# A change to a kernel

A Trainium2 kernel in raw Bass. Each change is traced through the code before it is run; then its result is given, and at the end why.

## The inputs

From the reference program:

~~~python
kernel_name = 'mk_seq_postln_d1_jaxref_r8_b0e0e8'
~~~

The reference program's inputs, by name, type and shape:

~~~text
L0_attn_x: float32 [16, 256, 256]
L0_attn_Wu: float32 [256, 256]
L0_attn_bu: float32 [256]
L0_attn_Wv: float32 [256, 256]
L0_attn_bv: float32 [256]
L0_attn_Wg1: float32 [64, 256]
L0_attn_bg1: float32 [64]
L0_attn_Wg2: float32 [256, 64]
L0_attn_bg2: float32 [256]
L0_attn_conv_w: float32 [256, 1, 3]
L0_attn_conv_b: float32 [256]
L0_ffn_w_gate_up: float32 [2048, 256]
L0_ffn_w_proj: float32 [256, 1024]
~~~

## The kernel

This version passes the check below. Parts that the changes do not touch are left out, as marked.

~~~python
from contextlib import ExitStack
import concourse.bass as bass
from concourse import mybir
ALU = mybir.AluOpType
ACT = mybir.ActivationFunctionType
AX_X = mybir.AxisListType.X
F32 = mybir.dt.float32
F32R = mybir.dt.float32r
BF16 = mybir.dt.bfloat16
F16 = mybir.dt.float16
P = 128
LN_EPS = 1e-5
RMS_EPS = 2.0 ** -23
GROUP = 64
ROUND = 1.5 * 2.0 ** 23
def linear_attention_ternary_ffn(nc, x, Wu, bu, Wv, bv, Wg1, bg1, Wg2, bg2, conv_w, conv_b,
                                 w_gate_up, w_proj, out):
    batches, L, D = x.shape
    R = Wu.shape[0]
    DH = Wg1.shape[0]
    H = w_proj.shape[1]
    UB = 2
    UT = UB * L
    UNITS = batches // UB
    KD, KR, KH = D // P, R // P, H // P
    TT = UT // P
    QP = 4
    QB = KH // QP
    PP = 2
    QCOL = 2 * QB * D
    QG = QCOL // GROUP
# ... lines 32 to 35 left out
    with ExitStack() as ctx:
        def sb(name, shape, dt=F32):
            return ctx.enter_context(nc.sbuf_tensor(name, shape, dt))
        def sem(name):
            return ctx.enter_context(nc.semaphore(name))
# ... lines 41 to 51 left out
        bg1_sb = sb("bg1_sb", [P, 1])
        warm = sb("warm", [P, 1])
        zero_bias = sb("zero_bias", [P, 1])
        cw_sb = sb("cw_sb", [P, KD, 3])
        cw_mid = sb("cw_mid", [P, KD])
        cb_sb = sb("cb_sb", [P, KD])
        wuT_hi, wuT_lo = sb("wuT_hi", [P, KD, R], F32R), sb("wuT_lo", [P, KD, R], F32R)
        wvT_hi, wvT_lo = sb("wvT_hi", [P, KD, R], F32R), sb("wvT_lo", [P, KD, R], F32R)
        wg1T_hi, wg1T_lo = sb("wg1T_hi", [P, KD, P], F32R), sb("wg1T_lo", [P, KD, P], F32R)
        wg2T_hi, wg2T_lo = sb("wg2T_hi", [P, KR, P], F32R), sb("wg2T_lo", [P, KR, P], F32R)
        wgu_nat = sb("wgu_nat", [P, QP, 2 * QB, D])
        wp_nat = sb("wp_nat", [P, PP, H])
        w_bf = sb("w_bf", [P, QP + PP, QCOL], BF16)
        w_t = sb("w_t", [P, QP + PP, QCOL], BF16)
        w_sum = sb("w_sum", [P, QG])
        w_scale = sb("w_scale", [P, QP + PP, QG], BF16)
        w_rscale = sb("w_rscale", [P, QP + PP, QG])
        wguT = sb("wguT", [P, KD, 2 * H], BF16)
        wpT = sb("wpT", [P, KH, D], BF16)
        top = sb("top", [P, 4])
        alpha = sb("alpha", [P, 1])
        alpha_eps = sb("alpha_eps", [P, 1])
        x_tok = sb("x_tok", [P, 2, TT, D])
        xT = sb("xT", [P, KD, UT])
        xT_hi, xT_lo = sb("xT_hi", [P, KD, UT], F32R), sb("xT_lo", [P, KD, UT], F32R)
        convT = sb("convT", [P, KD, UT])
        h1 = sb("h1", [P, UT])
        h1_parts = sb("h1_parts", [P, UT], F32R)
        gateT = sb("gateT", [P, KR, UT])
        ugT = sb("ugT", [P, KR, UT])
        vgT = sb("vgT", [P, KR, UT])
        cumT = sb("cumT", [P, KR, UT])
        goT = sb("goT", [P, KR, UT])
        goT_hi, goT_lo = sb("goT_hi", [P, KR, UT], F32R), sb("goT_lo", [P, KR, UT], F32R)
        yT = sb("yT", [P, KD, UT])
        stats1, mom1 = sb("stats1", [P, TT, 6]), sb("mom1", [P, 4, TT])
        veps1, rstd1, shift1 = sb("veps1", [P, TT]), sb("rstd1", [P, TT]), sb("shift1", [P, TT])
        x1_tok = sb("x1_tok", [P, 2, TT, D])
        x1T_hi, x1T_lo = sb("x1T_hi", [P, KD, UT], F16), sb("x1T_lo", [P, KD, UT], F16)
        silu = sb("silu", [P, 3, UT])
        hT = sb("hT", [P, 3, UT])
        hT_hi, hT_lo = sb("hT_hi", [P, KH, UT], F16), sb("hT_lo", [P, KH, UT], F16)
        SQ = 4
        sq = sb("sq", [P, SQ, UT])
        sq_sum = sb("sq_sum", [P, UT])
        sq_hi, sq_lo = sb("sq_hi", [P, UT], F16), sb("sq_lo", [P, UT], F16)
        rms_base, rms_inv = sb("rms_base", [P, TT]), sb("rms_inv", [P, TT])
        z = sb("z", [P, TT, D])
        stats2, mom2 = sb("stats2", [P, TT, 6]), sb("mom2", [P, 4, TT])
        veps2, rstd2, shift2 = sb("veps2", [P, TT]), sb("rstd2", [P, TT]), sb("shift2", [P, TT])
        out_tok = sb("out_tok", [P, TT, D])
        ps_attn = ctx.enter_context(nc.psum_tensor("ps_attn", [P, 2, UT], F32))
        ps_gu = ctx.enter_context(nc.psum_tensor("ps_gu", [P, 2, 2, UT], F32))
        ps_down = ctx.enter_context(nc.psum_tensor("ps_down", [P, TT, D], F32))
        gu_pairs = [ps_gu[:, 0], ps_gu[:, 1], ps_down[:].rearrange("p (s a) d -> p s (a d)", s=2)]
        ps_ytok = ps_gu[:, 0].rearrange("p a b -> p (a b)").rearrange("p (t d) -> p t d", d=D)
        ps_x1T = ps_attn
        w_pairs = [gu_pairs[n] for n in (1, 2, 1, 0, 0, 2)]
        ps_ss = ps_gu[:, 1, 0, 0:2 * TT].rearrange("p (t e) -> p t e", e=2)
        ident_zero, ident_ready = sem("ident_zero"), sem("ident_ready")
        consts_dve, restart_ready, bias_ready = sem("consts_dve"), sem("restart_ready"), sem("bias_ready")
        x_in = [sem("x_in_even"), sem("x_in_odd")]
        bg1_in, bg2_in, table_warm = sem("bg1_in"), sem("bg2_in"), sem("table_warm")
        w_small_in, wu_in, wv_in, wg_in, proj_in = (sem(n) for n in ("w_small_in", "wu_in", "wv_in", "wg_in", "proj_in"))
        gu_in = [sem(f"gu_in{q}") for q in range(QP)]
        wa_turned, wa_hi, wa_lo = sem("wa_turned"), sem("wa_hi"), sem("wa_lo")
        w_chain = sem("w_chain")
        w_cast, w_scales, w_divided, w_ternary, w_scaled, w_diff, w_turned, w_evac = (
            [sem(f"{n}{q}") for q in range(QP + PP)]
            for n in ("w_cast", "w_scales", "w_divided", "w_ternary", "w_scaled", "w_diff", "w_turned", "w_evac"))
        scale_top, scale_all, alpha_ready = sem("scale_top"), sem("scale_all"), sem("alpha_ready")
        x_turned, x_copied, x_hi, x_lo = sem("x_turned"), sem("x_copied"), sem("x_hi"), sem("x_lo")
        conv_mid, conv_tap, tap_product = sem("conv_mid"), sem("conv_tap"), sem("tap_product")
        h1_mm, h1_relu, h1_hi, h1_lo = sem("h1_mm"), sem("h1_relu"), sem("h1_hi"), sem("h1_lo")
        gate_mm, gate_tanh, gate_ready = sem("gate_mm"), sem("gate_tanh"), sem("gate_ready")
        u_mm, ug_made, cum_made = sem("u_mm"), sem("ug_made"), sem("cum_made")
        v_mm, vg_made, go_made = sem("v_mm"), sem("vg_made"), sem("go_made")
        go_hi, go_lo_first, go_lo_second = sem("go_hi"), sem("go_lo_first"), sem("go_lo_second")
        uv_mm, y_made, y_turned = sem("uv_mm"), sem("y_made"), sem("y_turned")
        bn1_stats, bn1_mom, bn1_veps = sem("bn1_stats"), sem("bn1_mom"), sem("bn1_veps")
        bn1_rstd, bn1_shift, x1_norm = sem("bn1_rstd"), sem("bn1_shift"), sem("x1_norm")
        x1_turned, x1_hi, x1_lo = sem("x1_turned"), sem("x1_hi"), sem("x1_lo")
        gu_mm, silu_made, h_made, h_hi, h_lo = (sem(n) for n in ("gu_mm", "silu_made", "h_made", "h_hi", "h_lo"))
        sq_made, sq_added, sqs_hi, sqs_lo = sem("sq_made"), sem("sq_added"), sem("sqs_hi"), sem("sqs_lo")
        ss_mm, down_mm, rms_based, rms_ready = sem("ss_mm"), sem("down_mm"), sem("rms_based"), sem("rms_ready")
        z_made, bn2_stats, bn2_mom, bn2_veps = sem("z_made"), sem("bn2_stats"), sem("bn2_mom"), sem("bn2_veps")
        bn2_rstd, bn2_shift, out_norm = sem("bn2_rstd"), sem("bn2_shift"), sem("out_norm")
        last_norm = sem("last_norm")
        out_free = sem("out_free")
        def turned(bank, at):
            return bank[:, at:at + 2 * P].rearrange("p (k r) -> p k r", k=KD)
        wa_parts = [[((wg1T_hi, wg1T_lo), turned(ps_gu[:, 1, 0], 0)), ((wg2T_hi, wg2T_lo), turned(ps_gu[:, 1, 0], 2 * P))],
                    [((wuT_hi, wuT_lo), ps_gu[:, 0, 0].rearrange("p (k r) -> p k r", k=KD))],
                    [((wvT_hi, wvT_lo), ps_gu[:, 0, 1].rearrange("p (k r) -> p k r", k=KD))]]
        def before(k):
            return k - 3 if k >= 3 else max(m for m in range(KH) if m % 3 == k % 3) - KH
        def tap_slices(tap):
            return (slice(1, L), slice(0, L - 1)) if tap == 0 else (slice(0, L - 1), slice(1, L))
        def later(u):
            return not isinstance(u, int) or u > 0
        block = ctx.enter_context(nc.Block())
        @block.sync
        def _(sp):
            def load_x(j, c):
                u = 2 * j + c
                if not isinstance(u, int) or u >= 2:
                    sp.wait_ge(x_turned, KD * (u - 1))
                sp.dma_start(x_tok[:, c % 2], x_units[u]).then_inc(x_in[c % 2], 16)
            def store(j, c):
                u = 2 * j + c
                sp.wait_ge(out_norm, TT * (u + 1))
                sp.dma_start(out_units[u], out_tok[:]).then_inc(out_free, 16)
            load_x(0, 0)
            sp.dma_start(wg1_nat[0:DH, :], Wg1).then_inc(wg_in, 16)
            sp.dma_start(wg1_nat[DH:P, :], Wg1).then_inc(wg_in, 16)
# ... lines 167 to 188 left out
        def _(pool):
# ... lines 190 to 205 left out
            def per_group(t, q):
                return t[:, q].unsqueeze(2).to_broadcast([P, QG, GROUP])
            def divide_by_scale(q):
                pool.wait_ge(w_scales[q], 1)
                nc.gpsimd.tensor_tensor(w_t[:, q].rearrange("p (g e) -> p g e", e=GROUP),
                                        w_bf[:, q].rearrange("p (g e) -> p g e", e=GROUP),
                                        per_group(w_rscale, q), ALU.mult).then_inc(w_divided[q], 1)
            def scale_ternary(q):
                pool.wait_ge(w_ternary[q], 1)
                t = w_t[:, q].rearrange("p (g e) -> p g e", e=GROUP)
                nc.gpsimd.tensor_tensor(t, t, per_group(w_scale, q), ALU.mult).then_inc(w_scaled[q], 1)
            def difference(q):
                pool.wait_ge(w_scaled[q], 1)
                nc.gpsimd.tensor_tensor(w_t[:, q], w_t[:, q], w_bf[:, q], ALU.subtract).then_inc(w_diff[q], 1)
            def ln1_root(j, c):
                pool.wait_ge(bn1_veps, 2 * j + c + 1)
                nc.gpsimd.tensor_tensor(rstd1[:], veps1[:], minus_half[:], ALU.pow).then_inc(bn1_rstd, 1)
            def ln2_root(j, c):
                pool.wait_ge(bn2_veps, 2 * j + c + 1)
                nc.gpsimd.tensor_tensor(rstd2[:], veps2[:], minus_half[:], ALU.pow).then_inc(bn2_rstd, 1)
            def rms_root(j, c):
                pool.wait_ge(rms_based, 2 * j + c + 1)
                nc.gpsimd.tensor_tensor(rms_inv[:], rms_base[:], minus_half[:], ALU.pow).then_inc(rms_ready, 1)
            def add_square(j, c, k):
                u = 2 * j + c
                pool.wait_ge(sq_made, KH * u + k + 1)
                if k > 1:
                    pool.wait_ge(sq_added, (KH - 1) * u + k - 1)
                elif later(u):
                    pool.wait_ge(sqs_lo, u)
                first = sq[:, 0] if k == 1 else sq_sum[:]
                nc.gpsimd.tensor_tensor(sq_sum[:], first, sq[:, k % SQ], ALU.add).then_inc(sq_added, 1)
            def split_go(j, c):
                u = 2 * j + c
                pool.wait_ge(go_hi, KR * (u + 1))
                if later(u):
                    pool.wait_ge(uv_mm, KD * u)
                nc.gpsimd.tensor_tensor(goT_lo[:, 1], goT[:, 1], goT_hi[:, 1].bitcast(F32),
                                        ALU.subtract).then_inc(go_lo_second, 1)
            def add_taps():
                for n, tap in enumerate((0, 2)):
                    to, of = tap_slices(tap)
                    for k in range(KD):
                        if n == 0:
                            pool.wait_ge(conv_mid, k + 1)
                        else:
                            pool.wait_ge(conv_tap, k + 1)
                        pool.wait_ge(tap_product, n * KD + k + 1)
                        acc = convT[:, k].rearrange("p (b l) -> p b l", b=UB)[:, :, to]
                        product = sq[:, n * KD + k].rearrange("p (b l) -> p b l", b=UB)[:, :, of]
                        nc.gpsimd.tensor_tensor(acc, acc, product, ALU.add).then_inc(conv_tap, 1)
            def first_part(j, c):
                if later(2 * j + c):
                    ln2_root(j, c - 1)
                add_square(j, c, 1)
            def second_part(j, c, attn=True):
                add_square(j, c, 2)
                if attn:
                    split_go(j, c + 1)
                add_square(j, c, 3)
                for k in range(4, KH - 1):
                    add_square(j, c, k)
                if attn:
                    ln1_root(j, c + 1)
                add_square(j, c, KH - 1)
                rms_root(j, c)
            pool.wait_ge(consts_dve, 4)
            divide_by_scale(0)
            scale_ternary(0)
            divide_by_scale(1)
            add_taps()
            scale_ternary(1)
            divide_by_scale(4)
            ln1_root(0, 0)
            scale_ternary(4)
            divide_by_scale(2)
            pool.wait_ge(scale_top, 1)
            nc.gpsimd.partition_all_reduce(top[:, 1:2], top[:, 0:1], P, bass.bass_isa.ReduceOp.max).then_inc(scale_all, 1)
            divide_by_scale(3)
            scale_ternary(2)
            divide_by_scale(5)
            scale_ternary(3)
            scale_ternary(5)
            difference(5)
            first_part(0, 0)
            with pool.Fori(0, UNITS // 2 - 1) as j:
                for c in range(2):
                    second_part(j, c)
                    first_part(j, c + 1)
            second_part(0, UNITS - 2)
            first_part(0, UNITS - 1)
            second_part(0, UNITS - 1, attn=False)
            ln2_root(0, UNITS - 1)
        @block.scalar
        def _(act):
            act.dma_start(wu_nat[:], Wu.rearrange("(c p) d -> p c d", p=P)).then_inc(wu_in, 16)
            act.dma_start(wv_nat[:], Wv.rearrange("(c p) d -> p c d", p=P)).then_inc(wv_in, 16)
            nc.scalar.activation(warm[:], nc.const_aps.tensor(0.0, (P, 1), F32), ACT.Silu).then_inc(table_warm, 1)
            def round_weights(n):
                act.wait_ge(wa_turned, n + 1)
                for dst, src in wa_parts[n]:
                    nc.scalar.activation(dst[0][:], src, ACT.Copy).then_inc(wa_hi, 1)
            def cast_weights(q):
                src = wgu_nat[:, q].rearrange("p b d -> p (b d)") if q < QP else wp_nat[:, q - QP]
                if q < QP:
                    act.wait_ge(gu_in[q], 32)
                else:
                    act.wait_ge(proj_in, 16)
                nc.scalar.activation(w_bf[:, q], src, ACT.Copy).then_inc(w_cast[q], 1)
            def evacuate_gate_up(q):
                act.wait_ge(w_turned[q], 1)
                for k in range(KD):
                    src = w_pairs[q][:, k].rearrange("p (s m) -> p s m", s=2)
                    dst = wguT[:, k].rearrange("p (s q m) -> p s q m", s=2, q=QP)[:, :, q]
                    nc.scalar.activation(dst, src, ACT.Copy).then_inc(w_evac[q], 1)
            def evacuate_proj(q):
                act.wait_ge(w_turned[QP + q], 1)
                nc.scalar.activation(wpT[:, :, q * P:(q + 1) * P], w_pairs[QP + q].rearrange("p a (k m) -> p (a k) m", m=P),
                                     ACT.Copy).then_inc(w_evac[QP + q], 1)
            def copy_x(j, c):
                u = 2 * j + c
                if later(u):
                    act.wait_ge(x_lo, KD * u)
                    act.wait_ge(conv_tap, 2 * KD * u)
                for k in range(KD):
                    act.wait_ge(x_turned, KD * u + k + 1)
                    nc.scalar.activation(xT[:, k], ps_attn[:, k], ACT.Copy).then_inc(x_copied, 1)
            def round_x(j, c):
                u = 2 * j + c
                if later(u):
                    act.wait_ge(v_mm, KR * u)
                for k in range(KD):
                    act.wait_ge(x_copied, KD * u + k + 1)
                    nc.scalar.activation(xT_hi[:, k], xT[:, k], ACT.Copy).then_inc(x_hi, 1)
            def conv_middle(j, c):
                u = 2 * j + c
                if later(u):
                    act.wait_ge(y_made, KD * u)
                else:
                    act.wait_ge(bias_ready, 2)
                for k in range(KD):
                    nc.scalar.activation(convT[:, k], xT[:, k], ACT.Identity, bias=cb_sb[:, k:k + 1],
                                         scale=cw_mid[:, k:k + 1]).then_inc(conv_mid, 1)
            def tap_products():
                for n, tap in enumerate((0, 2)):
                    for k in range(KD):
                        nc.scalar.activation(sq[:, n * KD + k], xT[:, k], ACT.Identity, bias=zero_bias[:, 0:1],
                                             scale=cw_sb[:, k, tap:tap + 1]).then_inc(tap_product, 1)
            def relu_h1(j, c):
                u = 2 * j + c
                act.wait_ge(h1_mm, u + 1)
                if later(u):
                    act.wait_ge(h1_lo, u)
                nc.scalar.activation(h1[:], ps_attn[:, 0], ACT.Relu, bias=bg1_sb[:, 0:1]).then_inc(h1_relu, 1)
                act.wait_ge(h1_relu, u + 1)
                if later(u):
                    act.wait_ge(gate_mm, KR * u)
                nc.scalar.activation(h1_parts[:], h1[:], ACT.Copy).then_inc(h1_hi, 1)
            def tanh_gates(j, c):
                u = 2 * j + c
                if later(u):
                    act.wait_ge(vg_made, KR * u)
                for m in range(KR):
                    act.wait_ge(gate_mm, KR * u + m + 1)
                    nc.scalar.activation(gateT[:, m], ps_attn[:, m], ACT.Tanh, bias=bg2_half[:, m:m + 1],
                                         scale=0.5).then_inc(gate_tanh, 1)
            def round_go(j, c):
                u = 2 * j + c
                if later(u):
                    act.wait_ge(uv_mm, KD * u)
                for m in range(KR):
                    act.wait_ge(go_made, KR * u + m + 1)
                    nc.scalar.activation(goT_hi[:, m], goT[:, m], ACT.Copy).then_inc(go_hi, 1)
            def normalize1(j, c):
                u = 2 * j + c
                act.wait_ge(bn1_shift, u + 1)
                for t in range(TT):
                    nc.scalar.activation(x1_tok[:, c % 2, t], ps_ytok[:, t], ACT.Identity, bias=shift1[:, t:t + 1],
                                         scale=rstd1[:, t:t + 1]).then_inc(x1_norm, 1)
            def round_x1(j, c):
                u = 2 * j + c
                if later(u):
                    act.wait_ge(gu_mm, KH * u)
                for k in range(KD):
                    act.wait_ge(x1_turned, KD * u + k + 1)
                    nc.scalar.activation(x1T_hi[:, k], ps_x1T[:, k], ACT.Copy).then_inc(x1_hi, 1)
            def silu_gate(j, c, k):
                u = 2 * j + c
                act.wait_ge(gu_mm, KH * u + k + 1)
                if k >= 3 or later(u):
                    act.wait_ge(h_made, KH * u + before(k) + 1)
                nc.scalar.activation(silu[:, k % 3], gu_pairs[k % 3][:, 0], ACT.Silu).then_inc(silu_made, 1)
            def round_h(j, c, k):
                u = 2 * j + c
                act.wait_ge(h_made, KH * u + k + 1)
                if k == 0 and later(u):
                    act.wait_ge(down_mm, TT * u)
                nc.scalar.activation(hT_hi[:, k], hT[:, k % 3], ACT.Copy).then_inc(h_hi, 1)
                if k >= SQ:
                    act.wait_ge(sq_added, (KH - 1) * u + max(1, k - SQ))
                elif k == 0 and later(u):
                    act.wait_ge(sq_added, (KH - 1) * u)
                nc.scalar.activation(sq[:, k % SQ], hT[:, k % 3], ACT.Square, scale=2.0 ** -9).then_inc(sq_made, 1)
            def round_square_sum(j, c):
                u = 2 * j + c
                act.wait_ge(sq_added, (KH - 1) * (u + 1))
                nc.scalar.activation(sq_hi[:], sq_sum[:], ACT.Copy).then_inc(sqs_hi, 1)
            def normalize2(j, c, tiles=TT):
                u = 2 * j + c
                act.wait_ge(bn2_shift, u + 1)
                act.wait_ge(out_free, 16 * (u + 1))
                for t in range(tiles):
                    nc.scalar.activation(out_tok[:, t], z[:, t], ACT.Identity, bias=shift2[:, t:t + 1],
                                         scale=rstd2[:, t:t + 1]).then_inc(out_norm, 1)
            def first_part(j, c, attn=True):
                if attn:
                    relu_h1(j, c + 1)
                silu_gate(j, c, 0)
                silu_gate(j, c, 1)
                if attn:
                    tanh_gates(j, c + 1)
                round_h(j, c, 0)
                silu_gate(j, c, 2)
                round_h(j, c, 1)
                if attn and later(2 * j + c):
                    normalize2(j, c - 1)
            def second_part(j, c, attn=True, ahead=True):
                round_h(j, c, 2)
                silu_gate(j, c, 3)
                silu_gate(j, c, 4)
                if attn:
                    round_go(j, c + 1)
                round_h(j, c, 3)
                silu_gate(j, c, 5)
                round_h(j, c, 4)
                silu_gate(j, c, 6)
                round_h(j, c, 5)
                if attn:
                    round_h(j, c, 6)
                    silu_gate(j, c, 7)
                else:
                    silu_gate(j, c, 7)
                    round_h(j, c, 6)
                round_h(j, c, 7)
                if ahead:
                    copy_x(j, c + 2)
                    round_x(j, c + 2)
                if attn:
                    normalize1(j, c + 1)
                round_square_sum(j, c)
                if not attn:
                    normalize2(j, c - 1)
                if attn:
                    round_x1(j, c + 1)
                if ahead:
                    conv_middle(j, c + 2)
# ... lines 462 to 506 left out
        def _(dve):
# ... lines 508 to 513 left out
            def split_weights(n):
                dve.wait_ge(wa_hi, (2, 3, 4)[n])
                for dst, src in wa_parts[n]:
                    nc.vector.tensor_tensor(dst[1][:], src, dst[0][:].bitcast(F32), ALU.subtract).then_inc(wa_lo, 1)
            def half_gate_bias():
                dve.wait_ge(bg2_in, 16)
                nc.vector.tensor_scalar(bg2_half[:], bg2_sb[:], 0.5, None, ALU.mult).then_inc(bias_ready, 1)
            def middle_tap():
                dve.wait_ge(w_small_in, 16 * 4)
                nc.vector.tensor_scalar(cw_mid[:], cw_sb[:, :, 1], 1.0, None, ALU.add).then_inc(bias_ready, 1)
            chained = [0]
            def link(instruction):
                chained[0] += 1
                instruction.then_inc(w_chain, 1)
                dve.wait_ge(w_chain, chained[0])
            def group_scales(q):
                dve.wait_ge(w_cast[q], 1)
                w = w_bf[:, q].rearrange("p (g e) -> p g e", e=GROUP)
                link(nc.vector.tensor_reduce(w_sum[:], w, AX_X, ALU.add, apply_absolute_value=True))
                link(nc.vector.tensor_scalar(w_scale[:, q], w_sum[:], 1.0 / GROUP, 1e-8, ALU.mult, ALU.max))
                nc.vector.reciprocal(w_rscale[:, q], w_scale[:, q]).then_inc(w_scales[q], 1)
            def ternary(q, divided=False):
                w = w_bf[:, q].rearrange("p (g e) -> p g e", e=GROUP)
                t = w_t[:, q].rearrange("p (g e) -> p g e", e=GROUP)
                if divided:
                    dve.wait_ge(w_divided[q], 1)
                else:
                    dve.wait_ge(w_scales[q], 1)
                    link(nc.vector.tensor_tensor(t, w, w_rscale[:, q].unsqueeze(2).to_broadcast([P, QG, GROUP]), ALU.mult))
                link(nc.vector.tensor_scalar(w_t[:, q], w_t[:, q], -1.0, 1.0, ALU.max, ALU.min))
                nc.vector.tensor_scalar(w_t[:, q], w_t[:, q], ROUND, ROUND, ALU.add, ALU.subtract).then_inc(w_ternary[q], 1)
            def difference(q):
                dve.wait_ge(w_scaled[q], 1)
                nc.vector.tensor_tensor(w_t[:, q], w_t[:, q], w_bf[:, q], ALU.subtract).then_inc(w_diff[q], 1)
            def hidden_scale():
                dve.wait_ge(scale_all, 1)
                link(nc.vector.tensor_tensor(top[:, 2:3], top[:, 1:2], top[:, 1:2], ALU.mult))
                link(nc.vector.reciprocal(top[:, 3:4], top[:, 2:3]))
                link(nc.vector.tensor_scalar(alpha[:], top[:, 3:4], 2.0 ** 15 / (2 * D) ** 2, None, ALU.mult))
                link(nc.vector.tensor_tensor(top[:, 2:3], alpha[:], alpha[:], ALU.mult))
                nc.vector.tensor_scalar(alpha_eps[:], top[:, 2:3], RMS_EPS, None, ALU.mult).then_inc(alpha_ready, 1)
                dve.wait_ge(alpha_ready, 1)
            def split_x(j, c):
                u = 2 * j + c
                if later(u):
                    dve.wait_ge(v_mm, KR * u)
                for k in range(KD):
                    dve.wait_ge(x_hi, KD * u + k + 1)
                    nc.vector.tensor_tensor(xT_lo[:, k], xT[:, k], xT_hi[:, k].bitcast(F32),
                                            ALU.subtract).then_inc(x_lo, 1)
            def conv_taps(j, c, tap):
                u = 2 * j + c
                to, of = tap_slices(tap)
                if tap == 0:
                    dve.wait_ge(conv_mid, KD * (u + 1))
                else:
                    dve.wait_ge(conv_tap, KD * (2 * u + 1))
                for k in range(KD):
                    acc = convT[:, k].rearrange("p (b l) -> p b l", b=UB)[:, :, to]
                    src = xT[:, k].rearrange("p (b l) -> p b l", b=UB)[:, :, of]
                    nc.vector.scalar_tensor_tensor(acc, src, cw_sb[:, k, tap:tap + 1], acc, ALU.mult,
                                                   ALU.add).then_inc(conv_tap, 1)
            def split_h1(j, c):
                u = 2 * j + c
                dve.wait_ge(h1_hi, u + 1)
                nc.vector.tensor_tensor(h1_parts[DH:P, :], h1[DH:P, :], h1_parts[DH:P, :].bitcast(F32),
                                        ALU.subtract).then_inc(h1_lo, 1)
            def gates(j, c):
                u = 2 * j + c
                dve.wait_ge(gate_tanh, KR * (u + 1))
                nc.vector.tensor_scalar(gateT[:], gateT[:], 1.0, None, ALU.add).then_inc(gate_ready, 1)
            def gate_u(j, c):
                u = 2 * j + c
                dve.wait_ge(gate_ready, u + 1)
                for m in range(KR):
                    dve.wait_ge(u_mm, KR * u + m + 1)
                    nc.vector.scalar_tensor_tensor(ugT[:, m], ps_attn[:, m], bu_sb[:, m:m + 1], gateT[:, m],
                                                   ALU.add, ALU.mult).then_inc(ug_made, 1)
                dve.wait_ge(ug_made, KR * (u + 1))
                nc.vector.tensor_tensor_scan(cumT[:].rearrange("p m t -> p (m t)"), restart[:],
                                             ugT[:].rearrange("p m t -> p (m t)"), 0.0, ALU.mult,
                                             ALU.add).then_inc(cum_made, 1)
            def gate_v(j, c):
                u = 2 * j + c
                dve.wait_ge(cum_made, u + 1)
                if later(u):
                    dve.wait_ge(go_lo_second, u)
                for m in range(KR):
                    dve.wait_ge(v_mm, KR * u + m + 1)
                    nc.vector.scalar_tensor_tensor(vgT[:, m], ps_attn[:, m], bv_sb[:, m:m + 1], gateT[:, m],
                                                   ALU.add, ALU.mult).then_inc(vg_made, 1)
                for m in range(KR):
                    dve.wait_ge(vg_made, KR * u + m + 1)
                    nc.vector.tensor_tensor(goT[:, m], cumT[:, m], vgT[:, m], ALU.mult).then_inc(go_made, 1)
            def split_go(j, c, whole=False):
                u = 2 * j + c
                dve.wait_ge(go_hi, KR * u + 1)
                if later(u):
                    dve.wait_ge(uv_mm, KD * u)
                nc.vector.tensor_tensor(goT_lo[:, 0], goT[:, 0], goT_hi[:, 0].bitcast(F32),
                                        ALU.subtract).then_inc(go_lo_first, 1)
                if whole:
                    dve.wait_ge(go_hi, KR * u + 2)
                    nc.vector.tensor_tensor(goT_lo[:, 1], goT[:, 1], goT_hi[:, 1].bitcast(F32),
                                            ALU.subtract).then_inc(go_lo_second, 1)
            def add_conv(j, c):
                u = 2 * j + c
                dve.wait_ge(conv_tap, 2 * KD * (u + 1))
                if later(u):
                    dve.wait_ge(y_turned, 2 * u)
                for k in range(KD):
                    dve.wait_ge(uv_mm, KD * u + k + 1)
                    nc.vector.scalar_tensor_tensor(yT[:, k], ps_attn[:, k], 0.25, convT[:, k], ALU.mult,
                                                   ALU.add).then_inc(y_made, 1)
            def moments(stats, mom, veps, mom_made, veps_made, u):
                nc.vector.tensor_tensor(mom[:, 0], stats[:, :, 1], stats[:, :, 4], ALU.add)
                nc.vector.tensor_tensor(mom[:, 1], stats[:, :, 1], stats[:, :, 4], ALU.subtract).then_inc(mom_made, 1)
                nc.vector.scalar_tensor_tensor(mom[:, 2], stats[:, :, 2], D * LN_EPS, stats[:, :, 5], ALU.add, ALU.add)
                dve.wait_ge(mom_made, 2 * u + 1)
                nc.vector.scalar_tensor_tensor(mom[:, 3], mom[:, 1], 0.25, mom[:, 1], ALU.mult,
                                               ALU.mult).then_inc(mom_made, 1)
                dve.wait_ge(mom_made, 2 * u + 2)
                nc.vector.scalar_tensor_tensor(veps[:], mom[:, 2], 1.0 / D, mom[:, 3], ALU.mult,
                                               ALU.add).then_inc(veps_made, 1)
            def stats_y(j, c):
                u = 2 * j + c
                if later(u):
                    dve.wait_ge(x1_norm, TT * u)
                for t in range(TT):
                    if t % 2 == 0:
                        dve.wait_ge(y_turned, 2 * u + t // 2 + 1)
                    nc.vector.bn_stats(stats1[:, t], ps_ytok[:, t]).then_inc(bn1_stats, 1)
                dve.wait_ge(bn1_stats, TT * (u + 1))
                moments(stats1, mom1, veps1, bn1_mom, bn1_veps, u)
            def shift_y(j, c):
                dve.wait_ge(bn1_rstd, 2 * j + c + 1)
                nc.vector.scalar_tensor_tensor(shift1[:], mom1[:, 0], -0.5, rstd1[:], ALU.mult,
                                               ALU.mult).then_inc(bn1_shift, 1)
            def split_x1(j, c):
                u = 2 * j + c
                if later(u):
                    dve.wait_ge(gu_mm, KH * u)
                for k in range(KD):
                    dve.wait_ge(x1_hi, KD * u + k + 1)
                    nc.vector.tensor_tensor(x1T_lo[:, k], ps_x1T[:, k], x1T_hi[:, k], ALU.subtract).then_inc(x1_lo, 1)
            def make_h(j, c, k):
                u = 2 * j + c
                dve.wait_ge(silu_made, KH * u + k + 1)
                if k >= 3 or later(u):
                    dve.wait_ge(sq_made, KH * u + before(k) + 1)
                    dve.wait_ge(h_lo, KH * u + before(k) + 1)
                nc.vector.scalar_tensor_tensor(hT[:, k % 3], gu_pairs[k % 3][:, 1], alpha[:, 0:1], silu[:, k % 3],
                                               ALU.mult, ALU.mult).then_inc(h_made, 1)
            def split_h(j, c, k):
                u = 2 * j + c
                dve.wait_ge(h_hi, KH * u + k + 1)
                if k == 0 and later(u):
                    dve.wait_ge(down_mm, TT * u)
                nc.vector.tensor_tensor(hT_lo[:, k], hT[:, k % 3], hT_hi[:, k], ALU.subtract).then_inc(h_lo, 1)
            def split_square_sum(j, c):
                u = 2 * j + c
                dve.wait_ge(sqs_hi, u + 1)
                nc.vector.tensor_tensor(sq_lo[:], sq_sum[:], sq_hi[:], ALU.subtract).then_inc(sqs_lo, 1)
            def rms_under_root(j, c):
                dve.wait_ge(ss_mm, 2 * j + c + 1)
                nc.vector.tensor_scalar(rms_base[:], ps_ss[:, :, 0], 2.0 ** 18 / H, alpha_eps[:, 0:1], ALU.mult,
                                        ALU.add).then_inc(rms_based, 1)
            def add_ffn(j, c, tiles=range(TT)):
                u = 2 * j + c
                dve.wait_ge(rms_ready, u + 1)
                for t in tiles:
                    dve.wait_ge(down_mm, TT * u + (3 if t < TT // 2 else TT))
                    nc.vector.scalar_tensor_tensor(z[:, t], ps_down[:, t], rms_inv[:, t:t + 1], x1_tok[:, c % 2, t],
                                                   ALU.mult, ALU.add).then_inc(z_made, 1)
            def stats_z(j, c, tiles=range(TT)):
                u = 2 * j + c
                for t in tiles:
                    dve.wait_ge(z_made, TT * u + t + 1)
                    nc.vector.bn_stats(stats2[:, t], z[:, t]).then_inc(bn2_stats, 1)
            def moments_z(j, c):
                u = 2 * j + c
                dve.wait_ge(bn2_stats, TT * (u + 1))
                moments(stats2, mom2, veps2, bn2_mom, bn2_veps, u)
            def shift_z(j, c):
                dve.wait_ge(bn2_rstd, 2 * j + c + 1)
                nc.vector.scalar_tensor_tensor(shift2[:], mom2[:, 0], -0.5, rstd2[:], ALU.mult,
                                               ALU.mult).then_inc(bn2_shift, 1)
            def first_part(j, c, attn=True):
                previous = later(2 * j + c)
                if previous:
                    add_ffn(j, c - 1)
                if attn:
                    split_h1(j, c + 1)
                    conv_taps(j, c + 1, 2)
                make_h(j, c, 0)
                if previous:
                    stats_z(j, c - 1)
                    moments_z(j, c - 1)
                make_h(j, c, 1)
                if attn:
                    gates(j, c + 1)
                split_h(j, c, 0)
                if previous:
                    shift_z(j, c - 1)
                make_h(j, c, 2)
                if attn:
                    gate_u(j, c + 1)
                split_h(j, c, 1)
            def second_part(j, c, attn=True, ahead=True):
                split_h(j, c, 2)
                make_h(j, c, 3)
                if attn:
                    gate_v(j, c + 1)
                make_h(j, c, 4)
                if attn:
                    split_go(j, c + 1)
                split_h(j, c, 3)
                make_h(j, c, 5)
                split_h(j, c, 4)
                make_h(j, c, 6)
                if attn:
                    add_conv(j, c + 1)
                split_h(j, c, 5)
                if attn:
                    split_h(j, c, 6)
                    make_h(j, c, 7)
                    stats_y(j, c + 1)
                else:
                    make_h(j, c, 7)
                    split_h(j, c, 6)
                split_h(j, c, 7)
                if attn:
                    shift_y(j, c + 1)
                if ahead:
                    split_x(j, c + 2)
                split_square_sum(j, c)
                if attn:
                    split_x1(j, c + 1)
                rms_under_root(j, c)
                if ahead:
                    conv_taps(j, c + 2, 0)
            split_x(0, 0)
            split_weights(0)
            split_weights(1)
            group_scales(0)
            split_h1(0, 0)
            half_gate_bias()
            ternary(0, divided=True)
            group_scales(1)
            split_weights(2)
            gates(0, 0)
            middle_tap()
            difference(0)
            gate_u(0, 0)
            gate_v(0, 0)
            ternary(1, divided=True)
            split_go(0, 0, whole=True)
            group_scales(4)
            add_conv(0, 0)
            difference(1)
            stats_y(0, 0)
            ternary(4, divided=True)
            shift_y(0, 0)
            split_x(0, 1)
            group_scales(2)
            split_x1(0, 0)
            group_scales(3)
            for q in range(QP):
                dve.wait_ge(w_scales[q], 1)
            nc.vector.tensor_reduce(top[:, 0:1], w_scale[:, 0:QP].rearrange("p q g -> p (q g)"), AX_X,
                                    ALU.max).then_inc(scale_top, 1)
            hidden_scale()
            difference(4)
            ternary(2, divided=True)
            make_h(0, 0, 0)
            split_h1(0, 1)
            group_scales(5)
            ternary(3, divided=True)
            difference(2)
            make_h(0, 0, 1)
            ternary(5, divided=True)
            gates(0, 1)
            make_h(0, 0, 2)
            difference(3)
            gate_u(0, 1)
            conv_taps(0, 1, 0)
            conv_taps(0, 1, 2)
            split_h(0, 0, 0)
            split_h(0, 0, 1)
            with dve.Fori(0, UNITS // 2 - 1) as j:
                for c in range(2):
                    second_part(j, c)
                    first_part(j, c + 1)
            second_part(0, UNITS - 2, ahead=False)
            first_part(0, UNITS - 1, attn=False)
            second_part(0, UNITS - 1, attn=False, ahead=False)
            dve.wait_ge(out_norm, TT * (UNITS - 1))
            for tiles in (range(TT // 2), range(TT // 2, TT)):
                add_ffn(0, UNITS - 1, tiles)
                stats_z(0, UNITS - 1, tiles)
            moments_z(0, UNITS - 1)
            shift_z(0, UNITS - 1)
            dve.wait_ge(bn2_shift, UNITS)
            dve.wait_ge(out_free, 16 * UNITS)
            for t in range(TT // 2, TT):
                nc.vector.tensor_scalar(out_tok[:, t], z[:, t], rstd2[:, t:t + 1], shift2[:, t:t + 1], ALU.mult,
                                        ALU.add).then_inc(last_norm, 1)
        @block.tensor
        def _(pe):
            def turn_attn_weights():
                pe.wait_ge(wg_in, 64)
                for k in range(KD):
                    nc.tensor.transpose(ps_gu[:, 1, 0, k * P:(k + 1) * P], wg1_nat[:, k * P:(k + 1) * P], ident[:])
                for m in range(KR):
                    last = nc.tensor.transpose(ps_gu[:, 1, 0, (2 + m) * P:(3 + m) * P],
                                               wg2_nat[:, m].rearrange("p e h -> p (e h)"), ident[:])
                last.then_inc(wa_turned, 1)
                for n, (loaded, nat) in enumerate(((wu_in, wu_nat), (wv_in, wv_nat))):
                    pe.wait_ge(loaded, 16)
                    for k in range(KD):
                        for m in range(KR):
                            last = nc.tensor.transpose(ps_gu[:, 0, n, k * R + m * P:k * R + (m + 1) * P],
                                                       nat[:, m, k * P:(k + 1) * P], ident[:])
                    last.then_inc(wa_turned, 1)
            def turn_weights(q):
                pe.wait_ge(w_diff[q], 1)
                for n in range(2 * KD * QB):
                    at = (n % (2 * QB)) * D + n // (2 * QB) * P if q < QP else n * P
                    dst = w_pairs[q].rearrange("p a (n m) -> p (a n) m", m=P)[:, n]
                    nc.tensor.matmul(dst, w_bf[:, q, at:at + P], ident_bf[:], start=True, stop=False)
                    last = nc.tensor.matmul(dst, w_t[:, q, at:at + P], ident_bf[:], start=False, stop=True)
                last.then_inc(w_turned[q], 1)
            def turn_x(j, c):
                u = 2 * j + c
                pe.wait_ge(x_in[c % 2], 16 * (j + c // 2 + 1))
                if later(u):
                    pe.wait_ge(y_made, KD * u)
                for k in range(KD):
                    for t in range(TT):
                        last = nc.tensor.transpose(ps_attn[:, k, t * P:(t + 1) * P],
                                                   x_tok[:, c % 2, t, k * P:(k + 1) * P], ident[:])
                    last.then_inc(x_turned, 1)
            def three_products(dst, w_hi, w_lo, a_hi, a_lo, kk, m):
                n = 0
                for k in range(kk):
                    ws = slice(m * P, (m + 1) * P)
                    for w, a in ((w_hi, a_hi), (w_hi, a_lo), (w_lo, a_hi)):
                        last = nc.tensor.matmul(dst, w[:, k, ws], a[:, k], start=(n == 0), stop=(n == 3 * kk - 1))
                        n += 1
                return last
            def h1_products(j, c):
                u = 2 * j + c
                pe.wait_ge(x_lo, KD * (u + 1))
                if later(u):
                    pe.wait_ge(x1_lo, KD * (u - 1) + 1)
                three_products(ps_attn[:, 0], wg1T_hi, wg1T_lo, xT_hi, xT_lo, KD, 0).then_inc(h1_mm, 1)
            def gate_products(j, c):
                u = 2 * j + c
                pe.wait_ge(h1_lo, u + 1)
                for m in range(KR):
                    nc.tensor.matmul(ps_attn[:, m], wg2T_hi[:, m], h1_parts[:], start=True, stop=False)
                    nc.tensor.matmul(ps_attn[:, m], wg2T_lo[:, m], h1_parts[:], start=False,
                                     stop=True).then_inc(gate_mm, 1)
            def u_products(j, c):
                u = 2 * j + c
                for m in range(KR):
                    pe.wait_ge(gate_tanh, KR * u + m + 1)
                    three_products(ps_attn[:, m], wuT_hi, wuT_lo, xT_hi, xT_lo, KD, m).then_inc(u_mm, 1)
            def v_products(j, c):
                u = 2 * j + c
                for m in range(KR):
                    pe.wait_ge(ug_made, KR * u + m + 1)
                    three_products(ps_attn[:, m], wvT_hi, wvT_lo, xT_hi, xT_lo, KD, m).then_inc(v_mm, 1)
# ... lines 887 to 899 left out
            def turn_y(j, c):
                u = 2 * j + c
                pe.wait_ge(y_made, KD * (u + 1))
                if later(u):
                    pe.wait_ge(h_made, KH * u - 1)
                for t in range(TT):
                    for k in range(KD):
                        last = nc.tensor.transpose(ps_ytok[:, t, k * P:(k + 1) * P], yT[:, k, t * P:(t + 1) * P], ident[:])
                    if t % 2 == 1:
                        last.then_inc(y_turned, 1)
            def turn_x1(j, c, ahead=True):
                u = 2 * j + c
                if ahead:
                    pe.wait_ge(x_copied, KD * (u + 2))
                pe.wait_ge(x1_norm, TT * (u + 1))
                for k in range(KD):
                    for t in range(TT):
                        last = nc.tensor.transpose(ps_x1T[:, k, t * P:(t + 1) * P],
                                                   x1_tok[:, c % 2, t, k * P:(k + 1) * P], ident[:])
                    last.then_inc(x1_turned, 1)
            def gate_up(j, c, k):
                u = 2 * j + c
                if k >= 3:
                    pe.wait_ge(h_made, KH * u + before(k) + 1)
                elif later(u) and k == 1:
                    pe.wait_ge(rms_based, u)
                elif later(u) and k == 2:
                    pe.wait_ge(z_made, TT * u)
                for s in range(2):
                    n = 0
                    for kd in range(KD):
                        if k == 0 and s == 0:
                            pe.wait_ge(x1_lo, KD * u + kd + 1)
                        for a in (x1T_hi, x1T_lo):
                            last = nc.tensor.matmul(gu_pairs[k % 3][:, s], wguT[:, kd, s * H + k * P:s * H + (k + 1) * P],
                                                    a[:, kd], start=(n == 0), stop=(n == 2 * KD - 1))
                            n += 1
                last.then_inc(gu_mm, 1)
            def down_block(t, k):
                nc.tensor.matmul(ps_down[:, t], hT_hi[:, k, t * P:(t + 1) * P], wpT[:, k], start=(k == 0), stop=False)
                return nc.tensor.matmul(ps_down[:, t], hT_lo[:, k, t * P:(t + 1) * P], wpT[:, k],
                                        start=False, stop=(k == KH - 1))
            def down_first_tiles(j, c):
                u = 2 * j + c
                pe.wait_ge(h_made, KH * u + 6)
                for k in range(KH - 1):
                    pe.wait_ge(h_lo, KH * u + k + 1)
                    down_block(0, k)
                for k in range(KH - 1):
                    down_block(TT // 2, k)
                pe.wait_ge(h_lo, KH * (u + 1))
                for t in (0, TT // 2):
                    down_block(t, KH - 1).then_inc(down_mm, 1)
            def down(t):
                for k in range(KH):
                    last = down_block(t, k)
                last.then_inc(down_mm, 1)
            def square_sums(j, c):
                u = 2 * j + c
                pe.wait_ge(sqs_lo, u + 1)
                for t in range(TT):
                    nc.tensor.matmul(ps_ss[:, t, 0:1], sq_hi[:, t * P:(t + 1) * P], ones_h[:, 0:1], start=True, stop=False)
                    last = nc.tensor.matmul(ps_ss[:, t, 0:1], sq_lo[:, t * P:(t + 1) * P], ones_h[:, 0:1],
                                            start=False, stop=True)
                last.then_inc(ss_mm, 1)
            def first_part(j, c, attn=True):
                if attn:
                    h1_products(j, c + 1)
                gate_up(j, c, 0)
                gate_up(j, c, 1)
                if attn:
                    gate_products(j, c + 1)
                gate_up(j, c, 2)
                if attn:
                    u_products(j, c + 1)
            def second_part(j, c, attn=True, ahead=True):
                gate_up(j, c, 3)
                if attn:
                    v_products(j, c + 1)
                pe.wait_ge(w_evac[5], 1)
                for k in range(4, KH - 1):
                    gate_up(j, c, k)
                if attn:
                    uv_products(j, c + 1)
                gate_up(j, c, KH - 1)
                if attn:
                    turn_y(j, c + 1)
                if ahead:
                    turn_x(j, c + 2)
                down_first_tiles(j, c)
                down(1)
                if attn:
                    turn_x1(j, c + 1, ahead)
                square_sums(j, c)
                down(3)
            pe.wait_ge(ident_ready, 2)
            turn_x(0, 0)
            turn_attn_weights()
            pe.wait_ge(wa_lo, 2)
            h1_products(0, 0)
            gate_products(0, 0)
            pe.wait_ge(wa_lo, 3)
            u_products(0, 0)
            pe.wait_ge(wa_lo, 4)
            v_products(0, 0)
            turn_weights(0)
            uv_products(0, 0)
            turn_y(0, 0)
            turn_x(0, 1)
            turn_weights(1)
            turn_x1(0, 0)
            pe.wait_ge(w_evac[0], KD)
            gate_up(0, 0, 0)
            h1_products(0, 1)
            gate_up(0, 0, 1)
            gate_products(0, 1)
            pe.wait_ge(w_evac[1], KD)
            gate_up(0, 0, 2)
            pe.wait_ge(h_made, 1)
            turn_weights(4)
            u_products(0, 1)
            pe.wait_ge(h_made, 2)
            turn_weights(2)
            pe.wait_ge(w_evac[4], 1)
            turn_weights(3)
            pe.wait_ge(h_made, 3)
            turn_weights(5)
            pe.wait_ge(w_evac[2], KD)
            pe.wait_ge(w_evac[3], KD)
            pe.wait_ge(consts_dve, 4)
            with pe.Fori(0, UNITS // 2 - 1) as j:
                for c in range(2):
                    second_part(j, c)
                    first_part(j, c + 1)
            second_part(0, UNITS - 2, ahead=False)
            first_part(0, UNITS - 1, attn=False)
            second_part(0, UNITS - 1, attn=False, ahead=False)
_INS = ['L0_attn_x', 'L0_attn_Wu', 'L0_attn_bu', 'L0_attn_Wv', 'L0_attn_bv', 'L0_attn_Wg1', 'L0_attn_bg1',
        'L0_attn_Wg2', 'L0_attn_bg2', 'L0_attn_conv_w', 'L0_attn_conv_b', 'L0_ffn_w_gate_up', 'L0_ffn_w_proj']
def kernel(**inputs):
    import numpy as _np
    import concourse.bacc as _bacc
    from concourse import mybir as _mybir
    from concourse.bass_utils import run_bass_kernel_spmd as _run
    nc = _bacc.Bacc("TRN2", target_bir_lowering=False, num_devices=1)
    arrays, args = {}, []
    for name in _INS:
        a = _np.ascontiguousarray(inputs[name])
        arrays[f"in_{name}"] = a
        args.append(nc.dram_tensor(f"in_{name}", a.shape, _mybir.dt.from_np(a.dtype), kind="ExternalInput").ap())
    shape = inputs["L0_attn_x"].shape
    out = nc.dram_tensor("out_0_dram", shape, _mybir.dt.float32, kind="ExternalOutput").ap()
    linear_attention_ternary_ffn(nc, *args, out)
    r = _run(nc, [arrays], core_ids=[0])
    return r.results[0]["out_0_dram"]
~~~

## The check

Each version is built for the chip and then run in the instruction-level simulator with its race detector on. The run must end, and the outputs must be finite and agree with the reference within bounds. A version can fail by a data race, a semaphore race, a deadlock, NaN or inf, wrong values, a read of memory that it has not written, or a refusal by the build. The simulator fills memory that was never written with NaN and refuses most reads of bytes that still belong to an earlier tile.

## Change 1, to the kernel above

~~~diff
--- before.py
+++ after.py
@@ -106,7 +106,7 @@
         gu_pairs = [ps_gu[:, 0], ps_gu[:, 1], ps_down[:].rearrange("p (s a) d -> p s (a d)", s=2)]
         ps_ytok = ps_gu[:, 0].rearrange("p a b -> p (a b)").rearrange("p (t d) -> p t d", d=D)
         ps_x1T = ps_attn
-        w_pairs = [gu_pairs[n] for n in (1, 2, 1, 0, 0, 2)]
+        w_pairs = [gu_pairs[n] for n in (1, 2, 0, 1, 0, 2)]
         ps_ss = ps_gu[:, 1, 0, 0:2 * TT].rearrange("p (t e) -> p t e", e=2)
         ident_zero, ident_ready = sem("ident_zero"), sem("ident_ready")
         consts_dve, restart_ready, bias_ready = sem("consts_dve"), sem("restart_ready"), sem("bias_ready")
@@ -286,7 +286,6 @@
             divide_by_scale(5)
             scale_ternary(3)
             scale_ternary(5)
-            difference(5)
             first_part(0, 0)
             with pool.Fori(0, UNITS // 2 - 1) as j:
                 for c in range(2):
@@ -589,6 +588,8 @@
                     dve.wait_ge(u_mm, KR * u + m + 1)
                     nc.vector.scalar_tensor_tensor(ugT[:, m], ps_attn[:, m], bu_sb[:, m:m + 1], gateT[:, m],
                                                    ALU.add, ALU.mult).then_inc(ug_made, 1)
+            def running_sum(j, c):
+                u = 2 * j + c
                 dve.wait_ge(ug_made, KR * (u + 1))
                 nc.vector.tensor_tensor_scan(cumT[:].rearrange("p m t -> p (m t)"), restart[:],
                                              ugT[:].rearrange("p m t -> p (m t)"), 0.0, ALU.mult,
@@ -718,6 +719,7 @@
                 make_h(j, c, 2)
                 if attn:
                     gate_u(j, c + 1)
+                    running_sum(j, c + 1)
                 split_h(j, c, 1)
             def second_part(j, c, attn=True, ahead=True):
                 split_h(j, c, 2)
@@ -765,6 +767,7 @@
             middle_tap()
             difference(0)
             gate_u(0, 0)
+            running_sum(0, 0)
             gate_v(0, 0)
             ternary(1, divided=True)
             split_go(0, 0, whole=True)
@@ -796,6 +799,8 @@
             make_h(0, 0, 2)
             difference(3)
             gate_u(0, 1)
+            difference(5)
+            running_sum(0, 1)
             conv_taps(0, 1, 0)
             conv_taps(0, 1, 2)
             split_h(0, 0, 0)
@@ -976,6 +981,7 @@
                 gate_up(j, c, 3)
                 if attn:
                     v_products(j, c + 1)
+                pe.wait_ge(w_evac[3], KD)
                 pe.wait_ge(w_evac[5], 1)
                 for k in range(4, KH - 1):
                     gate_up(j, c, k)
@@ -1018,14 +1024,13 @@
             pe.wait_ge(h_made, 1)
             turn_weights(4)
             u_products(0, 1)
+            pe.wait_ge(w_evac[4], 1)
+            turn_weights(2)
             pe.wait_ge(h_made, 2)
-            turn_weights(2)
-            pe.wait_ge(w_evac[4], 1)
             turn_weights(3)
             pe.wait_ge(h_made, 3)
             turn_weights(5)
             pe.wait_ge(w_evac[2], KD)
-            pe.wait_ge(w_evac[3], KD)
             pe.wait_ge(consts_dve, 4)
             with pe.Fori(0, UNITS // 2 - 1) as j:
                 for c in range(2):
~~~

### Trace

1. Hunks in order.
 - `w_pairs`: q=2 moves from PSUM pair 1 to pair 0, and q=3 from pair 0 to pair 1.
 - Pool loses `difference(5)`.
 - `gate_u` is cut, its scan becoming `running_sum` (`cumT`, `cum_made`).
 - `running_sum` follows `gate_u` in `first_part` and for unit 0.
 - For unit 1, DVE runs `difference(5)` between the two (`w_t[:, 5]`, `w_diff5`).
 - PE `second_part` gains `w_evac[3] >= KD`.
 - In the PE prologue `w_evac[4]` moves ahead of `turn_weights(2)`, `h_made 2` behind it, and the wait on `w_evac[3]` goes.

2. Sizes. `before` and the `k % 3` code with k up to 7 give KH=8, so QB=2. `down` and `down_first_tiles` cover tiles 0 to 3, so TT=4 and UT=512. One `[P, UT]` F32 row is 2048 bytes, one bank. Pair 0 is `ps_gu[:, 0]`, pair 1 is `ps_gu[:, 1]` and pair 2 is `ps_down`, two banks each. No allocation grows.

3. Does turn 4 or turn 2 overwrite live data in pair 0? `gate_up(0,0,0)` fills pair 0; `silu_gate` reads half 0, and `make_h(0,0,0)` reads half 1 after `silu_made`. `h_made >= 1` therefore covers both reads, and turn 4 waits for it. Turn 2 then waits for `w_evac[4] >= 1`. `evacuate_proj` is a single activation over the whole pair with one increment, so the bank is fully read. Safe.

4. Turn 3 in pair 1: q=0's evacuation was met by `w_evac[0] >= KD` before `gate_up(0,0,0)`. Then `gate_up(0,0,1)` wrote the pair, and `h_made >= 2` stands directly before `turn_weights(3)`. Turn 5 in pair 2 keeps `h_made >= 3`. The Trainium skill's PSUM page warns that engine pairs collide per bank and quadrant; these waits separate the PE writes from the ACT and DVE reads.

5. First loop trip, u=0. `gate_up(0,0,3)` writes pair 0; q=2's copies have finished through `w_evac[2] >= KD`. ACT may still be reading pair 1 for q=3, but those are different banks. `gate_up(0,0,4)` writes pair 1 and comes after the new `w_evac[3] >= KD`. `gate_up(0,0,5)` writes pair 2 after `w_evac[5]`. `v_products`, in between, uses `ps_attn`.

6. Is `wguT` read too early? `dst` is laid out `(s q m)` with m=256, so q covers k=2q and 2q+1. `gate_up` 3 needs q=1, waited for before `gate_up` 2; k=4,5 need q=2, waited for before the loop; k=6,7 need q=3, waited for before k=4. While `gate_up` 3 runs, evacuation 3 writes only the columns of k=6,7. On later trips the semaphore stays at KD, as nothing printed clears it, so the wait passes at once. The final calls behave alike.

7. Does `w_diff5` still have its producer ordered? DVE's `difference(5)` waits `w_scaled5`, raised by Pool's `scale_ternary(5)`, which waits on `w_ternary5` from DVE's earlier `ternary(5)`. `w_bf` was cast earlier, proved through `w_scales`. The operands match those DVE already uses for q=0 to 4. Pool's next step, `add_square(0,0,1)`, touches `sq` and `sq_sum` and needs nothing from the removed instruction.

8. Could DVE's later position make a cycle? `difference(5)` stands behind `gate_u(0,1)`, which needs `u_mm` 4. PE issues `u_products(0,1)` before turns 2, 3 and 5, so the only PE wait on `w_diff5` comes later. DVE's `difference(2)` precedes `make_h(0,0,1)` and `difference(3)` precedes `gate_u(0,1)`; neither needs a turn result. No cycle there.

9. `running_sum(0,1)` waits `ug_made >= 4` with KR=2, and its increments come from the preceding `gate_u`. `difference(5)` touches neither `ugT` nor `cumT`. The old `cumT` readers, the `goT` multiplies of unit 0, had `go_made` consumed by `round_go`, leading to `uv_mm`, `yT` and the next unit. `gate_v(0,1)` still waits `cum_made >= 2`. Both names are defined before use, and every `gate_u` call is followed by a scan.

10. PE now needs evacuation 4 before turn 2. The ACT prologue is in left-out lines, so its order of `evacuate_proj(0)` and `evacuate_gate_up(2)` is unseen. Were 2 ahead of 4, ACT would wait for `w_turned2` and PE for `w_evac4`. PE's order 4, 2, 3, 5 is printed; the reverse ACT order is not shown. `uv_products` is also partly left out, but its call positions are unchanged.

11. Weighing: bank reuse, `wguT` coverage and the `w_diff5` chain all close on printed lines. The riskiest new access is turn 2 writing pair 0 after turn 4, closed by `pe.wait_ge(w_evac[4], 1)`. The remaining risk is a deadlock from the unseen ACT order. The forecast is a pass.

Verdict before the run: it passes the check (chance of passing: 86 in 100).

### Result

The version passed the check.

## Why change 1 passed

A near version failed with a data race:

~~~text
PsumBankConflict: PSUM bank conflict (core 0): PE WRITE(ps_gu) and the earlier Activation READ(ps_gu) both use PSUM bank 2, partitions 0-31, and nothing orders them: the earlier instruction is Activation instruction #58 and engine PE is only synchronized with Activation instructions through #53.
Prior Instruction I-497 : ACT Activation wait:S[w_turned3]>=1 out=[dt.bfloat16@wguT_set+768:[[4096, 128], [1024, 2], [1, 256]]] in=[dt.float32@ps_gu_set:[[2048, 128], [1, 512]], 0, 1, 0] func=ActivationFunctionType.Copy  update:S[w_evac3]++1
[cut]
~~~

From that version to this one:

~~~diff
--- before.py
+++ after.py
@@ -107,5 +107,5 @@
         ps_ytok = ps_gu[:, 0].rearrange("p a b -> p (a b)").rearrange("p (t d) -> p t d", d=D)
         ps_x1T = ps_attn
-        w_pairs = [gu_pairs[n] for n in (1, 2, 1, 0, 0, 2)]
+        w_pairs = [gu_pairs[n] for n in (1, 2, 0, 1, 0, 2)]
         ps_ss = ps_gu[:, 1, 0, 0:2 * TT].rearrange("p (t e) -> p t e", e=2)
         ident_zero, ident_ready = sem("ident_zero"), sem("ident_ready")
@@ -982,5 +982,4 @@
                 if attn:
                     v_products(j, c + 1)
-                pe.wait_ge(w_evac[2], KD)
                 pe.wait_ge(w_evac[3], KD)
                 pe.wait_ge(w_evac[5], 1)
@@ -1026,10 +1025,11 @@
             turn_weights(4)
             u_products(0, 1)
+            pe.wait_ge(w_evac[4], 1)
+            turn_weights(2)
             pe.wait_ge(h_made, 2)
-            turn_weights(2)
-            pe.wait_ge(w_evac[4], 1)
             turn_weights(3)
             pe.wait_ge(h_made, 3)
             turn_weights(5)
+            pe.wait_ge(w_evac[2], KD)
             pe.wait_ge(consts_dve, 4)
             with pe.Fori(0, UNITS // 2 - 1) as j:
~~~

The place that could most easily break is the first `gate_up(j, c, 3)` of the loop. It writes `gu_pairs[0]` as the first statement of PE's `second_part`, ahead of `pe.wait_ge(w_evac[3], KD)`.

In the passing version `(1, 2, 0, 1, 0, 2)` puts q=2 in pair 0 and q=3 in pair 1. `pe.wait_ge(w_evac[2], KD)` before the loop covers pair 0, and the wait on `w_evac[3]` comes before `gate_up` 4, the first later write to pair 1.

The near version also waits for `w_evac[3]` only after `gate_up` 3, but its `(1, 2, 1, 0, 0, 2)` leaves q=3 in pair 0. The message shows the ACT copy that waits on `w_turned3`, reading `ps_gu` at offset 0, bank 2, with PE synchronized only through ACT #53 and not #58. The PE write is not printed in full; it is likely `gate_up(0, 0, 3)`.

The kernel before the change has the same mapping and is protected by `pe.wait_ge(w_evac[3], KD)` before the loop.

The deciding rule is from the message and the Trainium skill's PSUM page: a PE write and an ACT read of one bank and quadrant must be ordered. The chip does not arbitrate them.

The trace in hindsight. The forecast was right. Step 5 decided it: `gate_up(0,0,3)` meets q=2's pair behind `w_evac[2]`, and `gate_up` 4 meets q=3's pair behind `w_evac[3]`. The near version's message bears on the second of those waits: it names the copy that raises `w_evac3`, and nothing of `w_evac2`. Step 11 ranked turn 2 after turn 4 as riskiest; that access is closed as it says, though the near version broke at the place of step 5.



Step 10 rested on the left-out ACT prologue, and the result settles that the order there gives no deadlock in the simulator. The left-out part of `uv_products` lies behind the chain in step 9, and the run reported no race there.

To carry over. When a wait for a bank's evacuation moves from before a loop into its body, list every PE write that now precedes the wait and check that the remapped bank assignment puts none of them on the bank still being read.
